# A change to a kernel

A Trainium2 kernel in Tile for eight cores. Each change is traced through the code before it is run; then its result is given, and at the end why.

## The reference

~~~python
import numpy as np
import jax
import jax.numpy as jnp
def _softmax(x, axis=-1):
    return jax.nn.softmax(x, axis=axis)
def _gelu(x):
    return jax.nn.gelu(x, approximate=True)
def _silu(x):
    return jax.nn.silu(x)
def _sigmoid(x):
    return jax.nn.sigmoid(x)
def _layernorm(x, axis=-1, eps=1e-5):
    m = jnp.mean(x, axis=axis, keepdims=True)
    v = jnp.var(x, axis=axis, keepdims=True)
    return (x - m) / jnp.sqrt(v + eps)
def _scatter_add(tgt, idx, src, axis=0):
    return tgt.at[idx].add(src)
def _segment_sum(src, seg, n):
    return jax.ops.segment_sum(src, seg, n)
kernel_name = 'mk_conv_preact_d2_conv_nchw512_fcde54'
def setup_float32(seed: int = 0):
    np.random.seed(seed)
    _w = jnp.asarray
    def _rec_inputs():
        import jax
        import jax.numpy as jnp
        _gk = jax.random.key(0)
        x = -0.0002928 + 1 * jax.random.normal(jax.random.fold_in(_gk, 1), (8, 512, 32, 32), jnp.float32)
        return x
    x = _rec_inputs()
    def _L0_conv_setup():
        import jax, jax.numpy as jnp
        import numpy as np
        N_GROUPS = 32
        N_HEADS = 8
        GN_EPS = 1e-05
        key = jax.random.key(0)
        k1, k2, k3 = jax.random.split(key, 3)
        B, C, H, W = (8, 512, 32, 32)
        x = jax.random.normal(k1, (B, C, H, W), dtype=jnp.float32)
        gn_w = jnp.ones((C,), dtype=jnp.float32)
        gn_b = jnp.zeros((C,), dtype=jnp.float32)
        qkv_w = jax.random.normal(k2, (3 * C, C), dtype=jnp.float32) * 0.02
        qkv_b = jnp.zeros((3 * C,), dtype=jnp.float32)
        proj_w = jax.random.normal(k3, (C, C), dtype=jnp.float32) * 0.02
        proj_b = jnp.zeros((C,), dtype=jnp.float32)
        return {'x': x, 'gn_w': gn_w, 'gn_b': gn_b, 'qkv_w': qkv_w, 'qkv_b': qkv_b, 'proj_w': proj_w, 'proj_b': proj_b}
    _L0_conv_all = _L0_conv_setup()
    _L0_conv_in = {k: v for k, v in _L0_conv_all.items() if k in ('gn_w', 'gn_b', 'qkv_w', 'qkv_b', 'proj_w', 'proj_b', )}
    del _L0_conv_all
    def _L1_conv_setup():
        import jax, jax.numpy as jnp
        import numpy as np
        B, C, H, W = (4, 512, 32, 32)
        HEADS = 8
        EPS = 1e-05
        key = jax.random.key(0)
        ks = jax.random.split(key, 9)
        s = 1.0 / np.sqrt(C)
        return {'x': jax.random.normal(ks[0], (B, C, H, W), dtype=jnp.float32), 'w_q': jax.random.normal(ks[1], (C, C), dtype=jnp.float32) * s, 'w_k': jax.random.normal(ks[2], (C, C), dtype=jnp.float32) * s, 'w_v': jax.random.normal(ks[3], (C, C), dtype=jnp.float32) * s, 'w_head': jax.random.normal(ks[4], (HEADS, HEADS), dtype=jnp.float32) * (1.0 / np.sqrt(HEADS)), 'in_gamma': jnp.ones((HEADS,), dtype=jnp.float32) + 0.1 * jax.random.normal(ks[5], (HEADS,), dtype=jnp.float32), 'in_beta': 0.1 * jax.random.normal(ks[6], (HEADS,), dtype=jnp.float32), 'w_proj': jax.random.normal(ks[7], (C, C), dtype=jnp.float32) * s, 'b_proj': 0.02 * jax.random.normal(ks[8], (C,), dtype=jnp.float32)}
    _L1_conv_all = _L1_conv_setup()
    _L1_conv_in = {k: v for k, v in _L1_conv_all.items() if k in ('w_q', 'w_k', 'w_v', 'w_head', 'in_gamma', 'in_beta', 'w_proj', 'b_proj', )}
    del _L1_conv_all
    return {
        "x": x,
        "L0_conv_gn_w": _L0_conv_in["gn_w"],
        "L0_conv_gn_b": _L0_conv_in["gn_b"],
        "L0_conv_qkv_w": _L0_conv_in["qkv_w"],
        "L0_conv_qkv_b": _L0_conv_in["qkv_b"],
        "L0_conv_proj_w": _L0_conv_in["proj_w"],
        "L0_conv_proj_b": _L0_conv_in["proj_b"],
        "L1_conv_w_q": _L1_conv_in["w_q"],
        "L1_conv_w_k": _L1_conv_in["w_k"],
        "L1_conv_w_v": _L1_conv_in["w_v"],
        "L1_conv_w_head": _L1_conv_in["w_head"],
        "L1_conv_in_gamma": _L1_conv_in["in_gamma"],
        "L1_conv_in_beta": _L1_conv_in["in_beta"],
        "L1_conv_w_proj": _L1_conv_in["w_proj"],
        "L1_conv_b_proj": _L1_conv_in["b_proj"],
    }
def reference_float32(x, L0_conv_gn_w, L0_conv_gn_b, L0_conv_qkv_w, L0_conv_qkv_b, L0_conv_proj_w, L0_conv_proj_b, L1_conv_w_q, L1_conv_w_k, L1_conv_w_v, L1_conv_w_head, L1_conv_in_gamma, L1_conv_in_beta, L1_conv_w_proj, L1_conv_b_proj):
    import jax
    import jax.numpy as jnp
    def _L0_conv_ref(x, gn_w, gn_b, qkv_w, qkv_b, proj_w, proj_b):
        import jax, jax.numpy as jnp
        import numpy as np
        N_GROUPS = 32
        N_HEADS = 8
        GN_EPS = 1e-05
        b, c, h, w = x.shape
        t = h * w
        xf = x.reshape(b, c, t)
        xg = xf.reshape(b, N_GROUPS, c // N_GROUPS * t)
        mean = jnp.mean(xg, axis=-1, keepdims=True)
        var = jnp.var(xg, axis=-1, keepdims=True)
        normed = ((xg - mean) * jax.lax.rsqrt(var + GN_EPS)).reshape(b, c, t)
        normed = normed * gn_w[None, :, None] + gn_b[None, :, None]
        qkv = jnp.einsum('oc,bct->bot', qkv_w, normed) + qkv_b[None, :, None]
        q, k, v = jnp.split(qkv, 3, axis=1)
        ch = c // N_HEADS
        scale = 1.0 / np.sqrt(np.sqrt(ch)).astype(np.float32)
        q = (q * scale).reshape(b * N_HEADS, ch, t)
        k = (k * scale).reshape(b * N_HEADS, ch, t)
        v = v.reshape(b * N_HEADS, ch, t)
        weight = jnp.einsum('bct,bcs->bts', q, k)
        weight = jax.nn.softmax(weight.astype(jnp.float32), axis=-1).astype(q.dtype)
        a = jnp.einsum('bts,bcs->bct', weight, v).reshape(b, c, t)
        out = jnp.einsum('oc,bct->bot', proj_w, xf + a) + proj_b[None, :, None]
        return out.reshape(b, -1, h, w)
    def _L1_conv_ref(x, w_q, w_k, w_v, w_head, in_gamma, in_beta, w_proj, b_proj):
        import jax, jax.numpy as jnp
        import numpy as np
        B, C, H, W = (4, 512, 32, 32)
        HEADS = 8
        EPS = 1e-05
        b, c, h, w = x.shape
        heads = w_head.shape[0]
        hd = c // heads
        t = h * w
        scale = hd ** (-0.5)
        xf = x.reshape(b, c, t)
        q = jnp.einsum('oc,bct->bot', w_q, xf).reshape(b, heads, hd, t)
        k = jnp.einsum('oc,bct->bot', w_k, xf).reshape(b, heads, hd, t)
        v = jnp.einsum('oc,bct->bot', w_v, xf).reshape(b, heads, hd, t)
        attn = jnp.einsum('bhdq,bhdT->bhqT', q, k) * scale
        attn = jnp.einsum('gh,bhqT->bgqT', w_head, attn)
        attn = jax.nn.softmax(attn, axis=-1)
        mean = jnp.mean(attn, axis=(-2, -1), keepdims=True)
        var = jnp.var(attn, axis=(-2, -1), keepdims=True)
        attn = (attn - mean) / jnp.sqrt(var + EPS)
        attn = attn * in_gamma[None, :, None, None] + in_beta[None, :, None, None]
        out = jnp.einsum('bhqT,bhdT->bhqd', attn, v)
        out = out.reshape(b, t, c)
        out = out @ w_proj.T + b_proj
        return out.transpose(0, 2, 1).reshape(b, c, h, w)
    def _gn(v, G=32, eps=1e-5):
        B_, C_, H_, W_ = v.shape
        g = v.reshape(B_, G, C_ // G, H_, W_)
        m = jnp.mean(g, axis=(2, 3, 4), keepdims=True)
        s = jnp.var(g, axis=(2, 3, 4), keepdims=True)
        return ((g - m) / jnp.sqrt(s + eps)).reshape(v.shape)
    def _ln_c(v, eps=1e-6):
        m = jnp.mean(v, axis=1, keepdims=True)
        s = jnp.var(v, axis=1, keepdims=True)
        return (v - m) / jnp.sqrt(s + eps)
    def _ln_t(v, eps=1e-5):
        m = jnp.mean(v, axis=-1, keepdims=True)
        s = jnp.var(v, axis=-1, keepdims=True)
        return (v - m) / jnp.sqrt(s + eps)
    def _to_tokens(v):
        B_, C_, H_, W_ = v.shape
        return v.reshape(B_, C_, H_ * W_).transpose(0, 2, 1)
    def _from_tokens(t, like):
        B_, C_, H_, W_ = like.shape
        return t.transpose(0, 2, 1).reshape(B_, C_, H_, W_)
    x = x + _L0_conv_ref(_gn(x), L0_conv_gn_w, L0_conv_gn_b, L0_conv_qkv_w, L0_conv_qkv_b, L0_conv_proj_w, L0_conv_proj_b)
    x = x + _L1_conv_ref(_gn(x), L1_conv_w_q, L1_conv_w_k, L1_conv_w_v, L1_conv_w_head, L1_conv_in_gamma, L1_conv_in_beta, L1_conv_w_proj, L1_conv_b_proj)
    return x
def setup_inputs():
    return {k: jnp.asarray(v).astype(jnp.bfloat16) for k, v in setup_float32(0).items()}
def reference(**inputs):
    out = reference_float32(**{k: v.astype(jnp.float32) for k, v in inputs.items()})
    return jax.tree.map(lambda v: v.astype(jnp.bfloat16), out)
~~~

## The kernel

This version passes the check below. Lines that stand in the diff are not repeated here, as marked.

~~~python
from concourse import bass, mybir
from concourse.libnrt import PhysicalAddress, get_dma_mask_from_physical, logical_to_physical_core_id
F32 = mybir.dt.float32
BF = mybir.dt.bfloat16
ACTF = mybir.ActivationFunctionType
ALU = mybir.AluOpType
AX = mybir.AxisListType
PE = mybir.EngineType.PE
POOL = mybir.EngineType.Pool
P = 128
C = 512
T = 1024
H = 8
D = 64
CT = C // P
TT = T // P
def input_shard_spec():
    return {"x": (("core_a", "core_b", "hbm"), None, None, None)}
def kernel(tc, ins, outs):
    nc = tc.nc
    out = outs[0]
    x_d = ins["x"].rearrange("b (ct p) h w -> p (b ct) (h w)", p=P)
    const = tc.sbuf_pool(name="const", bufs=1)
    keep = tc.sbuf_pool(name="keep", bufs=1)
    psum = tc.psum_pool(name="psum", bufs=2)
    dram = tc.tile_pool(name="dram", bufs=1, space=bass.MemoryType.DRAM)
    with const as const, keep as keep, psum as psum, dram as dram, tc.manual_schedule(engines={PE}):
        _body(tc, nc, ins, out, x_d, const, keep, psum, dram)
def _body(tc, nc, ins, out, x_d, const, keep, psum, dram):
    mm = nc.tensor.matmul
    dve = nc.vector
    act = nc.scalar
    pool = nc.gpsimd
    def big(name="big"):
        return psum.tile([P, 1024], F32, name=name, tag="big", bufs=3)
    def small(shape, dtype=F32, name="small"):
        return psum.tile(shape, dtype, name=name, tag="small", bufs=2)
    l0_cm = tc.sbuf_pool(name="l0", bufs=1)
# ... lines 39 to 67 stand in the diff
                       pattern=[[-16, 8], [0, 16]], channel_multiplier=1)
# ... lines 69 to 163 stand in the diff
    pool.memset(v1[:, :, :, D : D + 1], 1.0)
    def qk_piece(dst, off, hp, th):
        ps = small([P, 512], name="qk_ps")
        o = off + hp
        for ct in range(CT):
            mm(ps[:], qkvT[:, ct, o * P : o * P + P], xn[:, ct, th * 512 : th * 512 + 512],
               start=ct == 0, stop=ct == CT - 1)
        dve.tensor_scalar(out=dst[:, hp, th * 512 : th * 512 + 512], in0=ps[:], scalar1=qkvb[:, o : o + 1],
                          scalar2=None, op0=ALU.add)
    def v_piece(dst, xin, w, woff, tt, eng):
        ps = small([P, 512], name="v_ps")
        for ct in range(CT):
            mm(ps[:], xin[:, ct, tt * P : tt * P + P], w[:, ct, woff : woff + 512],
               start=ct == 0, stop=ct == CT - 1)
        o = dst[:, tt, :, 0:D]
        i = ps[:].rearrange("p (h d) -> p h d", d=D)
        if eng == 0:
# ... lines 181 to 195 stand in the diff
        ps = small([P, CT, P], BF, name="at_ps")
        for ct in range(CT):
            nc.tensor.transpose(ps[:, ct, :], a_nat[:, tb, ct * P : ct * P + P], ident[:])
        dve.tensor_tensor(out=y0[:, :, tb * P : tb * P + P], in0=ps[:], in1=x1[:, :, tb * P : tb * P + P], op=ALU.add)
    def proj0(ot, th):
        ps = small([P, 512], name="pj_ps")
        sl = slice(th * 512, th * 512 + 512)
        for ct in range(CT):
            mm(ps[:], pjT[:, ct, ot * P : ot * P + P], y0[:, ct, sl], start=ct == 0, stop=ct == CT - 1)
        dve.scalar_tensor_tensor(out=xp[:, ot, sl], in0=ps[:], scalar=pb0[:, ot : ot + 1], in1=x_sb[:, ot, sl],
# ... lines 206 to 227 stand in the diff
        h = 2 * hp + hh
# ... lines 229 to 349 stand in the diff
        for t in range(TT):
            mm(st["po"][:, g, 0 : D + 1], st["e"][:, t, g, :], v2[:, t, 4 * st["grp"] + g, :], start=t == 0, stop=t == TT - 1)
    def sq1(st):
        po = st["po"]
        for g in range(4):
            for t in range(TT):
                mm(po[:, g, D + 1 : D + 2], st["e2"][:, t, g, :], ones_b[:], start=t == 0, stop=t == TT - 1)
        gs = slice(4 * st["grp"], 4 * st["grp"] + 4)
        r = st["r"]
        rr = rall1[:, gs, r]
        dve.reciprocal(out=rr, in_=po[:, :, D])
        dve.tensor_tensor(out=o_nat[:, gs, r, :], in0=po[:, :, 0:D], in1=rr.unsqueeze(2).broadcast_to([P, 4, D]), op=ALU.mult)
# ... lines 362 to 374 stand in the diff
        t = keep.tile([P, 4, 8], F32, name=f"fst{grp}")
        dve.tensor_tensor(out=t[:], in0=rall1[:, gs, :], in1=rall1[:, gs, :], op=ALU.mult)
        dve.tensor_tensor(out=t[:], in0=t[:], in1=sqall[:, gs, :], op=ALU.mult)
        p2 = keep.tile([P, 4], F32, name=f"fp2{grp}")
        dve.tensor_reduce(out=p2[:], in_=t[:], axis=AX.X, op=ALU.add)
        ps = small([P, 4], name="fs_ps")
# ... lines 381 to 387 stand in the diff
        bias = keep.tile([P, CT, 4], F32, name=f"bias{grp}")
        dve.tensor_tensor(out=bias[:], in0=ysum[:, :, gs], in1=cf[:].unsqueeze(1).broadcast_to([P, CT, 4]), op=ALU.mult)
        dve.tensor_tensor(out=bias[:], in0=bias[:], in1=pb1[:].unsqueeze(2).broadcast_to([P, CT, 4]), op=ALU.add)
        xb = keep.tile([P, CT, 4, P], BF, name=f"xb{grp}", tag="w1T1")
        for ot in range(4):
            dve.tensor_tensor(out=xb[:, ot], in0=xp[:, ot, grp * 512 : grp * 512 + 512].rearrange("p (g t) -> p g t", g=4),
                              in1=bias[:, ot, :].unsqueeze(2).broadcast_to([P, 4, P]), op=ALU.add)
        fin[grp] = (al, xb)
    oT = keep.tile([P, CT, 4, P], BF, name="oT", tag="w1T0")
    def fin_tr(grp, g):
        ps = small([P, CT, P], BF, name="ot_ps")
        on = o_nat[:, 4 * grp + g].rearrange("p r d -> p (r d)")
        for ct in range(CT):
            nc.tensor.transpose(ps[:, ct, :], on[:, ct * P : ct * P + P], ident[:])
        copy_any(oT[:, :, g, :], ps[:])
    def fin_proj(grp, ot):
        al, xb = fin[grp]
        if grp not in yo:
            yo[grp] = keep.tile([P, CT, 4, P], BF, name=f"yo{grp}", tag="w1T2")
        ps = small([P, 4, P], name="fp_ps")
        for ct in range(CT):
            mm(ps[:].rearrange("p a b -> p (a b)"), wpT[:, ct, ot * P : ot * P + P],
               oT[:, ct].rearrange("p a b -> p (a b)"), start=ct == 0, stop=ct == CT - 1)
        for g in range(4):
# ... lines 412 to 420 stand in the diff
                rank = arm.logical % 8
                base = arm.logical - rank
                phys = [logical_to_physical_core_id(base + r, arm.node_id_4, trn_type="TRN2") for r in range(8)]
                pa = PhysicalAddress.from_phys(phys[0], node_id=arm.node_id_4)
                mask = get_dma_mask_from_physical(arm.pa.phys, phys[0])
                for k in range(2):
                    cc.remote_dma(recv[k][:, rank].rearrange("p a f -> p (a f)"),
                                  yo[grp][:, 2 * k : 2 * k + 2].rearrange("p a b c -> p (a b c)"),
                                  remote_sem=cc.sems[k], pid=pa.pnc, routing_id=pa.rid, dma_engine_mask=mask)
                if rank == 0:
                    for k in range(2):
                        total = sum(bin(get_dma_mask_from_physical(ph, phys[0])).count("1") for ph in phys)
                        cc.wait_inc(cc.sems[k], total, acquire=[recv[k][:]])
        for k in range(2):
            for j in range(2):
                eng = nc.sync if j % 2 else nc.scalar
                ot = 2 * k + j
                dst = out[:, ot * P : ot * P + P].rearrange("b p h w -> p b (h w)")[:, :, grp * 512 : grp * 512 + 512]
# ... lines 439 to 462 stand in the diff
    for g in range(4):
        av1(prev, g)
    sq1(prev)
    for g in range(4):
        fin_tr(1, g)
    fin_stats(1)
    for ot in range(4):
# ... lines 470 to 474 stand in the diff
~~~

## The check

Each version is built for the chip and then run in the instruction-level simulator with its race detector on. The run must end, and the outputs must be finite and agree with the reference within bounds. A version can fail by a data race, a semaphore race, a deadlock, NaN or inf, wrong values, a read of memory that it has not written, or a refusal by the build. The simulator fills memory that was never written with NaN and refuses most reads of bytes that still belong to an earlier tile. Tile gives a tile its slot at its first write; tiles of one tag take their slots in the order in which the code first writes them, while other ready work may be reordered; a deadlock over slots is found when the kernel is built.

## Change 1, to the kernel above

~~~diff
--- before.py
+++ after.py
@@ -39,29 +39,39 @@
     l0 = l0_cm.__enter__()
     x_sb = l0.tile([P, CT, T], BF, name="x_sb")
     for ct in range(CT):
-        nc.sync.dma_start(out=x_sb[:, ct, :], in_=x_d[:, ct, :])
-    def load_nat(pl, w, n, name, eng):
-        t = pl.tile([P, n, C], BF, name=name)
-        src = w.rearrange("(n p) c -> p n c", p=P)
-        for i in range(0, n, 4):
-            eng.dma_start(out=t[:, i : i + 4, :], in_=src[:, i : i + 4, :])
-        return t
-    def colvec(w, n, name):
-        raw = const.tile([P, n], BF, name=name + "_raw")
-        nc.gpsimd.dma_start(out=raw[:], in_=w.rearrange("(n p) -> p n", p=P))
-        t = const.tile([P, n], F32, name=name)
-        pool.tensor_copy(t[:], raw[:])
-        return t
-    def rowvec(w, n, name):
-        raw = const.tile([P, n], BF, name=name + "_raw")
-        nc.gpsimd.dma_start(out=raw[:], in_=w.rearrange("(o n) -> o n", o=1).broadcast_to([P, n]))
-        t = const.tile([P, n], F32, name=name)
-        pool.tensor_copy(t[:], raw[:])
-        return t
-    ident = const.tile([P, P], BF, name="ident")
-    pool.memset(ident[:], 0.0)
-    pool.affine_select(out=ident[:], in_=ident[:], compare_op=ALU.not_equal, fill=1.0, base=0,
-                       pattern=[[-1, P]], channel_multiplier=1)
+        eng = nc.scalar if ct % 2 else nc.sync
+        eng.dma_start(out=x_sb[:, ct, :], in_=x_d[:, ct, :])
+    qkvT = l0.tile([P, CT, 3 * C], BF, name="qkvT")
+    wq = ins["L0_conv_qkv_w"]
+    for o, n in ((0, 128), (512, 128), (1024, 512), (640, 384), (128, 384)):
+        nc.sync.dma_start_transpose(out=qkvT[:, :, o : o + n], in_=wq[o : o + n, :])
+    pjT = l0.tile([P, CT, C], BF, name="pjT")
+    nc.sync.dma_start_transpose(out=pjT[:], in_=ins["L0_conv_proj_w"][:, :])
+    w1T = []
+    for k in ("L1_conv_w_q", "L1_conv_w_k", "L1_conv_w_v", "L1_conv_w_proj"):
+        t = keep.tile([P, CT, C], BF, name="T" + k, tag=f"w1T{len(w1T)}")
+        nc.sync.dma_start_transpose(out=t[:], in_=ins[k][:, :])
+        w1T.append(t)
+    cols_raw = const.tile([P, 28], BF, name="cols_raw")
+    cols = const.tile([P, 28], F32, name="cols")
+    col = {}
+    off = 0
+    for k, n in (("L0_conv_gn_w", CT), ("L0_conv_gn_b", CT), ("L0_conv_qkv_b", 12), ("L0_conv_proj_b", CT),
+                 ("L1_conv_b_proj", CT)):
+        nc.scalar.dma_start(out=cols_raw[:, off : off + n], in_=ins[k].rearrange("(n p) -> p n", p=P))
+        col[k] = cols[:, off : off + n]
+        off += n
+    rows_raw = const.tile([P, 2, H], BF, name="rows_raw")
+    rows = const.tile([P, 2, H], F32, name="rows")
+    for i, k in enumerate(("L1_conv_in_gamma", "L1_conv_in_beta")):
+        nc.scalar.dma_start(out=rows_raw[:, i, :], in_=ins[k].rearrange("(o n) -> o n", o=1).broadcast_to([P, H]))
+    gam, bet = rows[:, 0, :], rows[:, 1, :]
+    gnw, gnb, qkvb, pb0, pb1 = (col[k] for k in ("L0_conv_gn_w", "L0_conv_gn_b", "L0_conv_qkv_b", "L0_conv_proj_b",
+                                                 "L1_conv_b_proj"))
+    wcol_raw = const.tile([P, H], BF, name="wcol_raw")
+    for h in range(H):
+        src = ins["L1_conv_w_head"][:, h : h + 1].rearrange("g o -> o g").broadcast_to([16, H])
+        nc.scalar.dma_start(out=wcol_raw[16 * h : 16 * h + 16, :], in_=src)
     gmat = const.tile([P, 8, 16], F32, name="gmat")
     pool.memset(gmat[:], 1.0 / 16.0)
     pool.affine_select(out=gmat[:], in_=gmat[:], compare_op=ALU.is_ge, fill=0.0, base=0,
@@ -69,95 +79,73 @@
     pool.affine_select(out=gmat[:], in_=gmat[:], compare_op=ALU.is_ge, fill=0.0, base=15,
                        pattern=[[16, 8], [0, 16]], channel_multiplier=-1)
     gmat2 = gmat[:].rearrange("p a b -> p (a b)")
-    qkvw = load_nat(l0, ins["L0_conv_qkv_w"], 12, "qkvw", nc.scalar)
-    gnw = colvec(ins["L0_conv_gn_w"], CT, "gnw")
-    gnb = colvec(ins["L0_conv_gn_b"], CT, "gnb")
-    qkvb = colvec(ins["L0_conv_qkv_b"], 12, "qkvb")
-    pb0 = colvec(ins["L0_conv_proj_b"], CT, "pb0")
-    pjw = load_nat(l0, ins["L0_conv_proj_w"], 4, "pjw", nc.sync)
-    w1nat = [load_nat(l0, ins[k], 4, k, nc.sync)
-             for k in ("L1_conv_w_q", "L1_conv_w_k", "L1_conv_w_v", "L1_conv_w_proj")]
-    pb1 = colvec(ins["L1_conv_b_proj"], CT, "pb1")
-    gam = rowvec(ins["L1_conv_in_gamma"], H, "gam")
-    bet = rowvec(ins["L1_conv_in_beta"], H, "bet")
-    wcol_raw = const.tile([P, H], BF, name="wcol_raw")
-    for h in range(H):
-        src = ins["L1_conv_w_head"][:, h : h + 1].rearrange("g o -> o g").broadcast_to([16, H])
-        nc.gpsimd.dma_start(out=wcol_raw[16 * h : 16 * h + 16, :], in_=src, )
+    neg_half = const.tile([P, 4], F32, name="neg_half")
+    pool.memset(neg_half[:], -0.5)
+    ident = const.tile([P, P], BF, name="ident")
+    pool.memset(ident[:], 0.0)
+    pool.affine_select(out=ident[:], in_=ident[:], compare_op=ALU.not_equal, fill=1.0, base=0,
+                       pattern=[[-1, P]], channel_multiplier=1)
+    ones_f = const.tile([P, P], F32, name="ones_f")
+    pool.memset(ones_f[:], 1.0)
+    ones_b = const.tile([P, 1], BF, name="ones_b")
+    pool.memset(ones_b[:], 1.0)
+    def rpow(o):
+        n = o.shape[-1]
+        pool.tensor_tensor(out=o, in0=o, in1=neg_half[:, 0:n], op=ALU.pow)
+    def group_sums(mv, ct):
+        m, v = mv[:, ct, 0:1], mv[:, ct, 1:2]
+        dve.scalar_tensor_tensor(out=v, in0=m, scalar=m, in1=v, op0=ALU.mult, op1=ALU.add)
+    def group_mm(mv, ct):
+        ps = small([P, 2], name="gn_ps")
+        mm(ps[:], gmat2, mv[:, ct, :], start=True, stop=True)
+        return ps
+    bst = keep.tile([P, CT, 2, 6], F32, name="bst")
+    mv0 = keep.tile([P, CT, 2], F32, name="mv0")
+    nv0 = keep.tile([P, CT], F32, name="nv0")
+    g0 = keep.tile([P, CT], F32, name="g0")
+    rr0 = keep.tile([P, CT, 2], F32, name="rr0")
+    ab0 = keep.tile([P, CT, 3], F32, name="ab0")
+    xn = l0.tile([P, CT, T], BF, name="xn")
+    x1 = l0.tile([P, CT, T], BF, name="x1")
+    eps = 1e-5
+    for ct in range(CT):
+        for s in range(2):
+            dve.bn_stats(out=bst[:, ct, s, :], in_=x_sb[:, ct, s * 512 : s * 512 + 512])
+        dve.bn_aggr(out=mv0[:, ct, :], in_=bst[:, ct, :, :])
+        group_sums(mv0, ct)
+        ps = group_mm(mv0, ct)
+        m = g0[:, ct : ct + 1]
+        dve.tensor_copy(m, ps[:, 0:1])
+        nv = nv0[:, ct : ct + 1]
+        dve.scalar_tensor_tensor(out=nv, in0=m, scalar=m, in1=ps[:, 1:2], op0=ALU.mult, op1=ALU.subtract)
+        dve.tensor_scalar(out=rr0[:, ct, 0:1], in0=nv, scalar1=-1.0, scalar2=eps, op0=ALU.mult, op1=ALU.add)
+        dve.tensor_scalar(out=rr0[:, ct, 1:2], in0=nv, scalar1=-1.0 - eps, scalar2=eps * eps, op0=ALU.mult, op1=ALU.add)
+        rpow(rr0[:, ct, :])
+    dve.tensor_copy(cols[:], cols_raw[:])
+    for ct in range(CT):
+        c1 = slice(ct, ct + 1)
+        a0, b0, c0 = ab0[:, ct, 0:1], ab0[:, ct, 1:2], ab0[:, ct, 2:3]
+        dve.tensor_tensor(out=a0, in0=rr0[:, ct, 1:2], in1=gnw[:, c1], op=ALU.mult)
+        dve.scalar_tensor_tensor(out=b0, in0=a0, scalar=g0[:, c1], in1=gnb[:, c1], op0=ALU.mult, op1=ALU.subtract)
+        dve.tensor_scalar(out=b0, in0=b0, scalar1=-1.0, scalar2=None, op0=ALU.mult)
+        dve.tensor_scalar(out=xn[:, ct, :], in0=x_sb[:, ct, :], scalar1=a0, scalar2=b0, op0=ALU.mult, op1=ALU.add)
+        dve.scalar_tensor_tensor(out=c0, in0=rr0[:, ct, 0:1], scalar=g0[:, c1], in1=qkvb[:, 8 + ct : 9 + ct],
+                                 op0=ALU.mult, op1=ALU.subtract)
+        pool.tensor_scalar(out=x1[:, ct, :], in0=x_sb[:, ct, :], scalar1=rr0[:, ct, 0:1], scalar2=c0,
+                           op0=ALU.mult, op1=ALU.subtract)
+    dve.tensor_copy(rows[:], rows_raw[:])
     dmod = const.tile([P, 16], F32, name="dmod")
     dve.tensor_reduce(out=dmod[:], in_=ident[:].rearrange("p (h q) -> p q h", q=16), axis=AX.X, op=ALU.add)
     wi = const.tile([P, H, 16], BF, name="wi")
     dve.tensor_tensor(out=wi[:], in0=wcol_raw[:].unsqueeze(2).broadcast_to([P, H, 16]),
                       in1=dmod[:].unsqueeze(1).broadcast_to([P, H, 16]), op=ALU.mult)
-    ones_f = const.tile([P, P], F32, name="ones_f")
-    pool.memset(ones_f[:], 1.0)
-    ones_b = const.tile([P, 1], BF, name="ones_b")
-    pool.memset(ones_b[:], 1.0)
     evac_rr = [0]
     def copy_any(o, i):
         evac_rr[0] += 1
-        if evac_rr[0] % 2:
+        if evac_rr[0] % 8 in (1, 4, 6):
             act.copy(out=o, in_=i)
         else:
             dve.tensor_copy(o, i)
-    def transpose_w(dst, nat, n):
-        for ct in range(CT):
-            for g in range(0, n, 4):
-                ps = small([P, 4, P], BF, name="wt_ps")
-                for i in range(4):
-                    nc.tensor.transpose(ps[:, i, :], nat[:, g + i, ct * P : ct * P + P], ident[:])
-                copy_any(dst[:, ct, g * P : (g + 4) * P].rearrange("p (a b) -> p a b", b=P), ps[:])
-    neg_half = const.tile([P, 4], F32, name="neg_half")
-    pool.memset(neg_half[:], -0.5)
-    def rsqrt_eps(o, v):
-        pool.tensor_scalar(out=o[:], in0=v[:], scalar1=1e-5, scalar2=None, op0=ALU.add)
-        pool.tensor_tensor(out=o[:], in0=o[:], in1=neg_half[:], op=ALU.pow)
-    def group_stats(mv, name):
-        st = keep.tile([P, CT, 2], F32, name=name + "_st")
-        dve.tensor_copy(st[:, :, 0], mv[:, :, 0])
-        dve.tensor_tensor(out=st[:, :, 1], in0=mv[:, :, 0], in1=mv[:, :, 0], op=ALU.mult)
-        dve.tensor_tensor(out=st[:, :, 1], in0=st[:, :, 1], in1=mv[:, :, 1], op=ALU.add)
-        ps = small([P, CT, 2], name=name + "_ps")
-        mm(ps[:].rearrange("p a b -> p (a b)"), gmat2, st[:].rearrange("p a b -> p (a b)"), start=True, stop=True)
-        g = keep.tile([P, CT, 2], F32, name=name + "_g")
-        dve.tensor_copy(g[:], ps[:])
-        m = g[:, :, 0]
-        v = keep.tile([P, CT], F32, name=name + "_v")
-        dve.tensor_tensor(out=v[:], in0=m, in1=m, op=ALU.mult)
-        dve.tensor_tensor(out=v[:], in0=g[:, :, 1], in1=v[:], op=ALU.subtract)
-        r = keep.tile([P, CT], F32, name=name + "_r")
-        rsqrt_eps(r, v)
-        return m, v, r
-    bst = keep.tile([P, CT, 2, 6], F32, name="bst")
-    mv0 = keep.tile([P, CT, 2], F32, name="mv0")
-    for ct in range(CT):
-        for s in range(2):
-            dve.bn_stats(out=bst[:, ct, s, :], in_=x_sb[:, ct, s * 512 : s * 512 + 512])
-        dve.bn_aggr(out=mv0[:, ct, :], in_=bst[:, ct, :, :])
-    qkvT = l0.tile([P, CT, 3 * C], BF, name="qkvT")
-    transpose_w(qkvT, qkvw, 12)
-    m0, v0, r0 = group_stats(mv0, "gn0")
-    sm = keep.tile([P, CT], F32, name="sm")
-    dve.tensor_tensor(out=sm[:], in0=r0[:], in1=r0[:], op=ALU.mult)
-    dve.tensor_tensor(out=sm[:], in0=sm[:], in1=v0[:], op=ALU.mult)
-    rsqrt_eps(sm, sm)
-    a0 = keep.tile([P, CT], F32, name="a0")
-    dve.tensor_tensor(out=a0[:], in0=r0[:], in1=sm[:], op=ALU.mult)
-    dve.tensor_tensor(out=a0[:], in0=a0[:], in1=gnw[:], op=ALU.mult)
-    b0 = keep.tile([P, CT], F32, name="b0")
-    dve.tensor_tensor(out=b0[:], in0=a0[:], in1=m0, op=ALU.mult)
-    dve.tensor_tensor(out=b0[:], in0=gnb[:], in1=b0[:], op=ALU.subtract)
-    xn = l0.tile([P, CT, T], BF, name="xn")
-    for ct in range(CT):
-        dve.tensor_scalar(out=xn[:, ct, :], in0=x_sb[:, ct, :], scalar1=a0[:, ct : ct + 1],
-                          scalar2=b0[:, ct : ct + 1], op0=ALU.mult, op1=ALU.add)
-    c0 = keep.tile([P, CT], F32, name="c0")
-    dve.tensor_tensor(out=c0[:], in0=r0[:], in1=m0, op=ALU.mult)
-    dve.tensor_tensor(out=c0[:], in0=qkvb[:, 8:12], in1=c0[:], op=ALU.subtract)
-    x1 = l0.tile([P, CT, T], BF, name="x1")
-    for ct in range(CT):
-        pool.tensor_scalar(out=x1[:, ct, :], in0=x_sb[:, ct, :], scalar1=r0[:, ct : ct + 1],
-                           scalar2=c0[:, ct : ct + 1], op0=ALU.mult, op1=ALU.add)
     qT = l0.tile([P, CT, T], BF, name="qT")
     kT = l0.tile([P, CT, T], BF, name="kT")
     v1 = l0.tile([P, TT, H, D + 1], BF, name="v1")
@@ -181,15 +169,29 @@
             act.copy(out=o, in_=i)
         else:
             dve.tensor_copy(o, i)
-    for off, dst in ((0, qT), (4, kT)):
+    def wave(jobs, xin, evac, between=()):
+        pss = [big() for _ in jobs]
+        for ct in range(CT):
+            for (w, o), ps in zip(jobs, pss):
+                for th in range(2):
+                    mm(ps[:, th * 512 : th * 512 + 512], w[:, ct, o : o + P], xin[:, ct, th * 512 : th * 512 + 512],
+                       start=ct == 0, stop=ct == CT - 1)
+            if ct < len(between):
+                between[ct]()
+        for i, ps in enumerate(pss):
+            evac(i, ps)
+    def evac_qk0(i, ps):
+        dst, o = ((qT, 0), (kT, 4))[i]
         for th in range(2):
-            qk_piece(dst, off, 0, th)
-    for tt in range(TT):
-        v_piece(v1, xn, qkvT, 2 * C, tt, tt % 2)
+            sl = slice(th * 512, th * 512 + 512)
+            if i == 0:
+                dve.tensor_scalar(out=dst[:, 0, sl], in0=ps[:, sl], scalar1=qkvb[:, o : o + 1], scalar2=None, op0=ALU.add)
+            else:
+                act.activation(dst[:, 0, sl], ps[:, sl], ACTF.Identity, bias=qkvb[:, o : o + 1], scale=1.0)
+    wave([(qkvT, 0), (qkvT, 512)], xn, evac_qk0)
     a_nat = l0.tile([P, TT, C], BF, name="a_nat")
     rall0 = keep.tile([P, H, TT], F32, name="rall0")
     y0 = l0.tile([P, CT, T], BF, name="y0")
-    pjT = l0.tile([P, CT, C], BF, name="pjT")
     xp = keep.tile([P, CT, T], BF, name="xp")
     bst1 = keep.tile([P, CT, 2, 6], F32, name="bst1")
     def a_transpose(tb):
@@ -206,22 +208,21 @@
                                  op0=ALU.add, op1=ALU.add)
         dve.bn_stats(out=bst1[:, ot, th, :], in_=xp[:, ot, sl])
     fillers = {}
-    def add_filler(g, t, fn):
-        fillers.setdefault((g, t), []).append(fn)
+    def add_filler(g, t, fn, *args):
+        fillers.setdefault((g, t), []).append(lambda: fn(*args))
+    for tt in range(TT):
+        add_filler(0, tt // 2, v_piece, v1, xn, qkvT, 2 * C, tt, 1)
     for hp in range(1, 4):
-        for k, (off, dst, th) in enumerate(((0, qT, 0), (4, kT, 0), (4, kT, 1), (0, qT, 1))):
-            add_filler(hp - 1, 2 * k + 1, lambda dst=dst, off=off, hp=hp, th=th: qk_piece(dst, off, hp, th))
-    add_filler(3, 1, lambda: transpose_w(pjT, pjw, 4))
+        add_filler(hp - 1, 1, qk_piece, kT, 4, hp, 0)
+        add_filler(hp - 1, 2, qk_piece, kT, 4, hp, 1)
+        add_filler(hp - 1, 3, qk_piece, qT, 0, hp, 0)
+        add_filler(hp + 2, 1, qk_piece, qT, 0, hp, 1)
     for i in range(4):
-        add_filler(5, 2 * i, lambda i=i: a_transpose(i))
-        add_filler(6, 2 * i, lambda i=i: proj0(i, 0))
-    ep_cm = tc.sbuf_pool(name="ep0", bufs=2)
+        add_filler(5 + (i + 1) // 4, (i + 1) % 4, a_transpose, i)
+        add_filler(6 + (2 * i + 1) // 4, (2 * i + 1) % 4, proj0, i, 0)
+    ep_cm = tc.sbuf_pool(name="ep0", bufs=3)
     ep = ep_cm.__enter__()
     groups = [(qh, hp) for qh in range(2) for hp in range(4)]
-    prev = None
-    def av0(e, qh, h, hh, qb, po):
-        for t in range(TT):
-            mm(po[:, qb, :], e[:, t, hh, qb * P : qb * P + P], v1[:, t, h, :], start=t == 0, stop=t == TT - 1)
     def av0_piece(state, k):
         e, qh, hp = state["e"], state["qh"], state["hp"]
         hh, qb = k // 4, k % 4
@@ -229,121 +230,135 @@
         if qb == 0:
             state["po"] = small([P, 4, D + 1], name="av_ps")
         po = state["po"]
-        av0(e, qh, h, hh, qb, po)
+        for t in range(TT):
+            mm(po[:, qb, :], e[:, t, hh, qb * P : qb * P + P], v1[:, t, h, :], start=t == 0, stop=t == TT - 1)
         if qb == 3:
             r = rall0[:, h, qh * 4 : qh * 4 + 4]
             dve.reciprocal(out=r, in_=po[:, :, D])
             dve.tensor_tensor(out=a_nat[:, qh * 4 : qh * 4 + 4, h * D : h * D + D], in0=po[:, :, 0:D],
                               in1=r.unsqueeze(2).broadcast_to([P, 4, D]), op=ALU.mult)
+    avq = []
     for gi, (qh, hp) in enumerate(groups):
         e = ep.tile([P, TT, 2, 512], BF, name="e0")
-        for t in range(TT):
-            ps = big()
-            for hh in range(2):
-                pr = slice(64 * hh, 64 * hh + 64)
-                mm(ps[:, hh * 512 : hh * 512 + 512], kT[pr, hp, t * P : t * P + P], qT[pr, hp, qh * 512 : qh * 512 + 512],
-                   start=True, stop=True)
-            act.activation(e[:, t, :, :].rearrange("p a b -> p (a b)"), ps[:], ACTF.Exp, scale=0.125)
-            if prev is not None:
-                av0_piece(prev, t)
-            for fn in fillers.get((gi, t), ()):
+        for pr2 in range(4):
+            pss = [big(), big()]
+            for j in range(2):
+                t = 2 * pr2 + j
+                for hh in range(2):
+                    pr = slice(64 * hh, 64 * hh + 64)
+                    mm(pss[j][:, hh * 512 : hh * 512 + 512], kT[pr, hp, t * P : t * P + P],
+                       qT[pr, hp, qh * 512 : qh * 512 + 512], start=True, stop=True)
+                act.activation(e[:, t, :, :].rearrange("p a b -> p (a b)"), pss[j][:], ACTF.Exp, scale=0.125)
+            if gi > 0 and (gi > 1 or pr2 > 0):
+                for _ in range(2):
+                    avq.pop(0)()
+            for fn in fillers.get((gi, pr2), ()):
                 fn()
-        prev = dict(e=e, qh=qh, hp=hp)
-    for t in range(TT):
-        av0_piece(prev, t)
+        st = dict(e=e, qh=qh, hp=hp)
+        avq += [lambda st=st, k=k: av0_piece(st, k) for k in range(TT)]
+    for fn in avq:
+        fn()
     for tb in range(4, 8):
         a_transpose(tb)
+    mv1 = keep.tile([P, CT, 2], F32, name="mv1")
+    mr1 = keep.tile([P, CT, 4], F32, name="mr1")
+    sx = keep.tile([P, CT], BF, name="sx")
+    dsx = keep.tile([P, CT], F32, name="dsx")
+    l1_cm = tc.sbuf_pool(name="l1", bufs=1)
+    def gn1_head(ot):
+        dve.bn_aggr(out=mv1[:, ot, :], in_=bst1[:, ot, :, :])
+        dve.tensor_copy(dsx[:, ot : ot + 1], mv1[:, ot, 0:1])
+        group_sums(mv1, ot)
+    def gn1_tail(ot):
+        ps = group_mm(mv1, ot)
+        m, r, b, nv = (mr1[:, ot, k : k + 1] for k in range(4))
+        dve.tensor_copy(m, ps[:, 0:1])
+        dve.scalar_tensor_tensor(out=nv, in0=m, scalar=m, in1=ps[:, 1:2], op0=ALU.mult, op1=ALU.subtract)
+        dve.tensor_scalar(out=r, in0=nv, scalar1=-1.0, scalar2=eps, op0=ALU.mult, op1=ALU.add)
+        rpow(r)
+        dve.scalar_tensor_tensor(out=b, in0=m, scalar=-1.0, in1=r, op0=ALU.mult, op1=ALU.mult)
+        dve.tensor_scalar(out=x2[:, ot, :], in0=xp[:, ot, :], scalar1=r, scalar2=b, op0=ALU.mult, op1=ALU.add)
+        dve.scalar_tensor_tensor(out=dsx[:, ot : ot + 1], in0=dsx[:, ot : ot + 1], scalar=r, in1=b,
+                                 op0=ALU.mult, op1=ALU.add)
+        dve.tensor_scalar(out=sx[:, ot : ot + 1], in0=dsx[:, ot : ot + 1], scalar1=float(T), scalar2=None, op0=ALU.mult)
+    x2 = keep.tile([P, CT, T], BF, name="x2", tag="x2o")
     for ot in range(4):
         proj0(ot, 1)
+        gn1_head(ot)
+        if ot >= 2:
+            gn1_tail(ot - 2)
     ep_cm.__exit__(None, None, None)
-    w1T = [keep.tile([P, CT, C], BF, name=f"w1T{i}", tag=f"w1T{i}") for i in range(4)]
-    for i in range(4):
-        transpose_w(w1T[i], w1nat[i], 4)
-    mv1 = keep.tile([P, CT, 2], F32, name="mv1")
-    for ct in range(CT):
-        dve.bn_aggr(out=mv1[:, ct, :], in_=bst1[:, ct, :, :])
-    m1, _, r1 = group_stats(mv1, "gn1")
-    b1 = keep.tile([P, CT], F32, name="b1")
-    dve.tensor_tensor(out=b1[:], in0=r1[:], in1=m1, op=ALU.mult)
-    dve.tensor_scalar(out=b1[:], in0=b1[:], scalar1=-1.0, scalar2=None, op0=ALU.mult)
     l0_cm.__exit__(None, None, None)
-    l1_cm = tc.sbuf_pool(name="l1", bufs=1)
     l1 = l1_cm.__enter__()
-    x2 = l1.tile([P, CT, T], BF, name="x2", tag="x2o")
-    for ct in range(CT):
-        dve.tensor_scalar(out=x2[:, ct, :], in0=xp[:, ct, :], scalar1=r1[:, ct : ct + 1],
-                          scalar2=b1[:, ct : ct + 1], op0=ALU.mult, op1=ALU.add)
-    qbd = l1.tile([P, CT, 8, 8, 2, 16], BF, name="qbd")
-    pool.memset(qbd[0:64, :, :, :, 1, :], 0.0)
-    pool.memset(qbd[64:128, :, :, :, 0, :], 0.0)
+    q2 = l1.tile([P, CT, T], BF, name="q2")
     k2 = l1.tile([P, CT, T], BF, name="k2")
     v2 = l1.tile([P, TT, H, D + 1], BF, name="v2")
     pool.memset(v2[:, :, :, D : D + 1], 1.0)
-    for j in range(4):
-        for th in range(2):
-            ps = small([P, 512], name="k2_ps")
+    w1jobs = [(k2, 1, 0), (q2, 0, 0), (k2, 1, 1), (q2, 0, 1), (k2, 1, 2), (q2, 0, 2), (k2, 1, 3), (q2, 0, 3)]
+    def wave1(js, between=()):
+        def evac(i, ps):
+            dst, _, j = js[i]
+            if i % 2:
+                act.copy(out=dst[:, j, :], in_=ps[:])
+            else:
+                dve.tensor_copy(dst[:, j, :], ps[:])
+        wave([(w1T[w], j * P) for _, w, j in js], x2, evac, between)
+    wave1(w1jobs[0:3], [lambda: gn1_tail(2), lambda: gn1_tail(3)])
+    for a in range(3, 8):
+        wave1(w1jobs[a : a + 1])
+    wpT = w1T[3]
+    ysum = keep.tile([P, CT, H], F32, name="ysum")
+    def ysum_piece():
+        vs_ps = small([P, H], name="vs_ps")
+        for hh in range(2):
+            for g in range(H):
+                for ct in range(CT):
+                    mm(vs_ps[64 * hh : 64 * hh + 64, g : g + 1], w1T[2][:, ct, g * D : g * D + D], sx[:, ct : ct + 1],
+                       start=ct == 0, stop=ct == CT - 1)
+        vs = keep.tile([P, H], BF, name="vs")
+        dve.tensor_copy(vs[:], vs_ps[:])
+        ys_ps = small([P, CT, H], name="ys_ps")
+        for ot in range(4):
             for ct in range(CT):
-                mm(ps[:], w1T[1][:, ct, j * P : j * P + P], x2[:, ct, th * 512 : th * 512 + 512],
-                   start=ct == 0, stop=ct == CT - 1)
-            act.copy(out=k2[:, j, th * 512 : th * 512 + 512], in_=ps[:])
-        ps = big()
-        for th in range(2):
-            for ct in range(CT):
-                mm(ps[:, th * 512 : th * 512 + 512], w1T[0][:, ct, j * P : j * P + P], x2[:, ct, th * 512 : th * 512 + 512],
-                   start=ct == 0, stop=ct == CT - 1)
-        for hh in range(2):
-            pr = slice(64 * hh, 64 * hh + 64)
-            dve.tensor_copy(qbd[pr, j, :, :, hh, :], ps[pr, :].rearrange("p (hi lo r) -> p r hi lo", lo=16, r=8))
-    for tt in range(TT):
-        v_piece(v2, x2, w1T[2], 0, tt, tt % 2)
-    wpT = w1T[3]
-    sx = keep.tile([P, CT], BF, name="sx")
-    dsx = keep.tile([P, CT], F32, name="dsx")
-    dve.tensor_tensor(out=dsx[:], in0=mv1[:, :, 0], in1=m1, op=ALU.subtract)
-    dve.scalar_tensor_tensor(out=sx[:], in0=dsx[:], scalar=float(T), in1=r1[:], op0=ALU.mult, op1=ALU.mult)
-    vs_ps = small([P, H], name="vs_ps")
-    for hh in range(2):
-        for g in range(H):
-            for ct in range(CT):
-                mm(vs_ps[64 * hh : 64 * hh + 64, g : g + 1], w1T[2][:, ct, g * D : g * D + D], sx[:, ct : ct + 1],
-                   start=ct == 0, stop=ct == CT - 1)
-    vs = keep.tile([P, H], BF, name="vs")
-    dve.tensor_copy(vs[:], vs_ps[:])
-    ysum = keep.tile([P, CT, H], F32, name="ysum")
-    ys_ps = small([P, CT, H], name="ys_ps")
-    for ot in range(4):
-        for ct in range(CT):
-            mm(ys_ps[:, ot, :], wpT[:, ct, ot * P : ot * P + P], vs[:], start=ct == 0, stop=ct == CT - 1)
-    dve.tensor_copy(ysum[:], ys_ps[:])
+                mm(ys_ps[:, ot, :], wpT[:, ct, ot * P : ot * P + P], vs[:], start=ct == 0, stop=ct == CT - 1)
+        dve.tensor_copy(ysum[:], ys_ps[:])
     s_keep = l1.tile([P, 4, 8, T], BF, name="s_keep")
-    o_nat = l1.tile([P, H, 8, D], BF, name="o_nat", tag="x2o")
+    o_nat = keep.tile([P, H, 8, D], BF, name="o_nat", tag="x2o")
     rall1 = keep.tile([P, H, 8], F32, name="rall1")
     sqall = keep.tile([P, H, 8], F32, name="sqall")
     sp_cm = tc.sbuf_pool(name="sp", bufs=2)
     sp = sp_cm.__enter__()
+    sn_cm = tc.sbuf_pool(name="sn", bufs=4)
+    sn = sn_cm.__enter__()
     ep1_cm = tc.sbuf_pool(name="ep1", bufs=2)
     ep1 = ep1_cm.__enter__()
     s_of = {}
-    def s_piece(r, hi):
+    def s_piece(r, hp):
         if r not in s_of:
             s_of[r] = s_keep[:, r] if r < 4 else sp.tile([P, 8, T], BF, name="s_tmp")
-        ps = big()
+        pss = [big(), big()]
         for th in range(2):
-            for j in range(4):
-                mm(ps[32 * j : 32 * j + 32, th * 512 : th * 512 + 512], qbd[:, j, r, hi, :, :].rearrange("p a b -> p (a b)"),
-                   k2[:, j, th * 512 : th * 512 + 512], start=True, stop=True, tile_position=(0, 32 * j))
-        copy_any(s_of[r][:, hi, :], ps[:])
+            for hh in range(2):
+                pr = slice(64 * hh, 64 * hh + 64)
+                mm(pss[hh][:, th * 512 : th * 512 + 512], q2[pr, hp, r::8], k2[pr, hp, th * 512 : th * 512 + 512],
+                   start=True, stop=True)
+        nat = sn.tile([P, 2, T], BF, name="s_nat")
+        for hh in range(2):
+            copy_any(nat[:, hh, :], pss[hh][:])
+            h = 2 * hp + hh
+            nc.sync.dma_start(out=s_of[r][16 * h : 16 * h + 16, :, :],
+                              in_=nat[:, hh, :])
     def mix_piece(e, r, grp, tp):
         ps = big()
-        psv = ps[:].rearrange("p (t g q) -> p t g q", t=2, g=4)
+        psv = ps[:].rearrange("p (t g lo hi) -> p t g lo hi", t=2, g=4, hi=8)
         for t in range(2):
             for hi in range(8):
-                mm(psv[:, t, :, hi * 16 : hi * 16 + 16], s_of[r][:, hi, (2 * tp + t) * P : (2 * tp + t) * P + P],
+                mm(psv[:, t, :, :, hi], s_of[r][:, hi, (2 * tp + t) * P : (2 * tp + t) * P + P],
                    wi[:, 4 * grp : 4 * grp + 4, :], start=True, stop=True)
         act.activation(e[:, 2 * tp : 2 * tp + 2, :, :].rearrange("p t g q -> p (t g q)"), ps[:], ACTF.Exp, scale=0.125)
-    def sq_piece(e, e2, half):
+    def sq_piece(e, e2, half, eng):
         s = slice(4 * half, 4 * half + 4)
-        dve.tensor_tensor(out=e2[:, s], in0=e[:, s], in1=e[:, s], op=ALU.mult)
+        eng.tensor_tensor(out=e2[:, s], in0=e[:, s], in1=e[:, s], op=ALU.mult)
     def av1(st, g):
         if "po" not in st:
             st["po"] = small([P, 4, D + 2], name="av1_ps")
@@ -362,13 +377,13 @@
         dve.tensor_copy(sqall[:, gs, r], po[:, :, D + 1])
     units = [(r, g) for r in (4, 5, 6, 7) for g in (0, 1)] + [(r, 0) for r in range(4)] + [(r, 1) for r in range(4)]
     s_sched = {}
-    for i in range(8):
-        r, g = units[i]
-        nr = r + 1 if r < 7 else 0
-        s_sched[i] = [(nr, 4 * g + k) for k in range(4)]
-    for i in range(8, 11):
-        s_sched[i] = [(units[i][0] + 1, k) for k in range(8)]
+    s_list = [(r, hp) for r in (0, 6, 7, 1, 2, 3) for hp in range(4)]
+    n_of = [2] * 8 + [3, 3, 2]
+    for i, n in enumerate(n_of):
+        s_sched[i] = s_list[:n]
+        s_list = s_list[n:]
     fin = {}
+    recvs = []
     yo = {}
     def fin_stats(grp):
         gs = slice(4 * grp, 4 * grp + 4)
@@ -381,7 +396,8 @@
         mm(ps[:], ones_f[:], p2[:], start=True, stop=True)
         al = keep.tile([P, 4], F32, name=f"al{grp}")
         dve.tensor_scalar(out=al[:], in0=ps[:], scalar1=1.0 / (T * T), scalar2=-1.0 / (T * T), op0=ALU.mult, op1=ALU.add)
-        rsqrt_eps(al, al)
+        dve.tensor_scalar(out=al[:], in0=al[:], scalar1=eps, scalar2=None, op0=ALU.add)
+        rpow(al[:])
         dve.tensor_tensor(out=al[:], in0=al[:], in1=gam[:, gs], op=ALU.mult)
         cf = keep.tile([P, 4], F32, name=f"cf{grp}")
         dve.scalar_tensor_tensor(out=cf[:], in0=al[:], scalar=-1.0 / T, in1=bet[:, gs], op0=ALU.mult, op1=ALU.add)
@@ -412,9 +428,11 @@
             dve.scalar_tensor_tensor(out=yo[grp][:, ot, g, :], in0=ps[:, g, :], scalar=al[:, g : g + 1], in1=xb[:, ot, g, :],
                                      op0=ALU.mult, op1=ALU.add)
     def send(grp):
-        recv = [sp.tile([P, 8, 2, 512], BF, name=f"recv{grp}{k}", tag="s_tmp") for k in range(2)]
-        for t in recv:
-            pool.memset(t[:], 0.0)
+        if not recvs:
+            recvs.extend(sp.tile([P, 8, 2, 512], BF, name=f"recv{k}", tag="s_tmp") for k in range(2))
+            for q in recvs:
+                pool.memset(q[:], 0.0)
+        recv = recvs
         with tc.collective(replica_groups=[list(range(8))], shared_outs=[t[:] for t in recv], sems=2,
                            alternate_barrier_sems=True) as cc:
             for arm in tc.SwitchCoreId([POOL], n=256):
@@ -439,24 +457,32 @@
                 eng.dma_start(out=dst, in_=recv[k][:, :, j, :])
     tail = {13: [lambda: fin_stats(0)] + [lambda g=g: fin_tr(0, g) for g in range(4)],
             14: [lambda ot=ot: fin_proj(0, ot) for ot in range(4)] + [lambda: send(0)]}
-    for hi in range(8):
-        s_piece(4, hi)
+    for hp in range(4):
+        s_piece(4, hp)
+        if hp < 2:
+            for tt in range(2):
+                v_piece(v2, x2, w1T[2], 0, 2 * hp + tt, tt % 2)
+    for hp in range(4):
+        s_piece(5, hp)
+        v_piece(v2, x2, w1T[2], 0, 4 + hp, hp % 2)
     prev = None
     for i, (r, grp) in enumerate(units):
         e = ep1.tile([P, TT, 4, P], BF, name="e1")
         e2 = ep1.tile([P, TT, 4, P], BF, name="e2")
-        ss = s_sched.get(i, [])
+        ss = list(s_sched.get(i, []))
         for tp in range(4):
             mix_piece(e, r, grp, tp)
             if tp % 2 == 1:
-                sq_piece(e, e2, tp // 2)
-            n = len(ss) // 4
-            for a in ss[tp * n : tp * n + n]:
-                s_piece(*a)
+                sq_piece(e, e2, tp // 2, pool if tp == 1 and ss else dve)
+            if ss and tp in (0, 2) or len(ss) > (tp < 2):
+                s_piece(*ss.pop(0))
             if prev is not None:
                 av1(prev, tp)
+        assert not ss
         if prev is not None:
             sq1(prev)
+        if i == 1:
+            ysum_piece()
         for fn in tail.get(i, ()):
             fn()
         prev = dict(e=e, e2=e2, r=r, grp=grp)
@@ -470,5 +496,6 @@
         fin_proj(1, ot)
     send(1)
     ep1_cm.__exit__(None, None, None)
+    sn_cm.__exit__(None, None, None)
     sp_cm.__exit__(None, None, None)
     l1_cm.__exit__(None, None, None)
~~~

### Trace

1. The hunks, in order.
 - Loads: `x_sb` goes over two queues. Weights arrive by `dma_start_transpose` on `nc.sync` into `qkvT`, `pjT` and `w1T0..3`. Vectors load into `cols_raw`, `rows_raw` and `wcol_raw` on `nc.scalar`.
 - First norm: per-`ct` statistics, `rpow`, and `a0/b0/c0` in `ab0`.
 - `wave`: several "big" PSUM tiles are filled together.
 - Layer 0 loop: `ep0` has 3 buffers, with an `avq` queue and new filler slots.
 - Second norm: `gn1_head/gn1_tail`. `x2` and `o_nat` move to `keep`, tag "x2o".
 - Layer 1: `q2` replaces `qbd`, `s_piece` goes through `sn` and a DMA, and `mix_piece` columns are reordered.
 - Schedule: `s_list`, `sq_piece` partly on Pool, `ysum_piece` at i=1, and `recvs` shared by both sends.

2. Transposed loads. The row ranges 0–128, 512–640, 1024–1536, 640–1024 and 128–512 cover all 1536 rows. Dtype is BF and row counts are multiples of 16, going DRAM to SBUF on an HWDGE queue. Could two transposing streams overlap and corrupt? The Trainium skill (DMA: Bandwidth & Descriptors) warns about streams on different queues; every transpose here is on `nc.sync`. For `out[p, ct, j] = w[j, ct*128+p]`, the blocked 3-D output is the natural reading. The builder's own definition is not printed.

3. Vectors. The widths are 4+4+12+4+4 = 28, equal to `cols`. `dve.tensor_copy(cols[:], cols_raw[:])` stands before the first `gnw`, `gnb` or `qkvb` read, and `rows` is copied before `fin_stats`. `neg_half` is memset before `rpow`, whose slices are 2, 1 and 4 wide.

4. First norm algebra. `group_sums` gives E[x²]. `nv = m*m - E2 = -v`. `rr0[0] = v+eps`. `rr0[1] = v(1+eps)+eps²`, and the old product under the root was (v+eps)(v/(v+eps)+eps), the same. `b0 = -(a0*m - gnb)`. `c0 = r*m - qkvb`, then `x1 = x*r - c0`. All signs agree with the removed code. Pool touches only SBUF here, and each DVE op has at most one PSUM tensor.

5. PSUM. "big" is 3×2 banks and "small" 2×1, 8 in all. `wave` with 3 jobs takes all three big tiles; each `th` half is its own bank, so interleaved accumulation groups do not clear each other's bits. `gn1_tail` inside it uses "small". After ct=0, `gn1_tail(2)` is issued, and after ct=1 `gn1_tail(3)`; ct=2 reads `x2[:,2]` only afterwards. `x2[:,0]` and `x2[:,1]` come from the proj loop at ot=2 and 3. No cycle on PE.

6. Layer 0 queue. After gi=0 there are 8 entries. gi=1 pops 6, leaving 2+8=10; each later group pops 8, so 10 remain at the end and are drained. Does `e0` run out of slots? At gi=3 the first write needs e(0), whose last two pieces are popped at gi=2, pr2=0. Three buffers suffice, and the same lag holds at gi=7.

7. Fillers. `v_piece` tt 0–7 all run in gi=0, before the first av at gi=1. `kT` hp and the first half of `qT` are written in gi=hp-1; the second half is at gi=hp+2, needed at gi=4+hp. `a_transpose(0)` sits at (5,1); group 3's last pieces k6, k7 are popped at (5,0), so `a_nat[:,0..3]` is complete. `a_transpose(3)` is at (6,0) and the first `proj0` at (6,1). One `po` plus one filler at a time fit the two small slots.

8. Second norm. `dsx = mean*r + b` equals (mean-m)*r; times T this is the old `sx`. `gn1_head(ot)` follows `proj0(ot,1)`, and the half 0 of `bst1` was written in gi 6 and 7.

9. Score layout. `q2[pr, hp, r::8]` has 128 tokens 8i+r as stationary columns. The two `hh` matmuls use different row tiles, but write separate tiles `pss[hh]`, so no bank is shared. The DMA takes `nat` [128,1024] into [16,8,1024]: source partition i goes to (i//8, i%8). So lo=i//8, hi=i%8, and `psv[:, t, :, :, hi]` over "(t g lo hi)" puts lo at column lo*8+hi = i, with 1024/(2·4·8)=16 for lo. The destination moves over partitions in dim 0 alone. Are unequal shapes accepted? Counts and innermost run match; no printed line rejects it, though the builder is not shown.

10. Schedule. r=4 and 5 fill both `s_tmp` slots. i=0,1 make r=0 (in `s_keep`); i=2,3 make r=6, whose slot r=4 was read last at i=1; i=4,5 make r=7 after r=5 ended at i=3. r=6 is read at i=4 and r=7 at i=6. r=1 is made at 6,7 and read at 9; r=2 ends at i=9 and is read at 10; r=3 ends at 10 and is read at 11. With 3 entries, pops fall at tp 0, 1, 2; with 2, at tp 0, 2. `assert not ss` holds; 16+8=24 entries.

11. Tag reuse. `x2`'s last reader is `v_piece` tt=7, before the units; `o_nat` is first written at i=1. `v2` tt 0–7 is complete before `av1`. `ysum_piece` reads `w1T[2]` and `w1T[3]` at i=1, with no `po` held after `sq1`; `oT`, `xb` and `yo` replace weights at i=13 or later, and `w1T3` is not replaced.

12. Space in layer 1. l1: 8192+8192+8320+65536 = 90240. sp 32768, sn 16384, ep1 32768: 172160. keep large: 16384+8192+8192 = 32768, total 204928. Small keep tiles come to about 2240 and const about 1984 with 32-byte padding: 209152. The Trainium skill (SBUF) gives about 208 KiB usable, so about 3,700 remain. Layer 0: 82048+49152 = 131200 plus about 37000, well inside.

13. Shared `recvs`. The second `send` drops its memset, which had ordered the new tile after the first output DMAs. Can a peer's second remote write land while rank 0 still stores the first result? The second collective names `shared_outs=[t[:] for t in recv]` on the very tiles those DMAs read, so the dependency tracking covers that declaration, and peers wait on the ready signals. All eight `rank` slices are rewritten, so stale data cannot remain on rank 0; other ranks keep zeros. The pool tag still has two tiles, after r=6 and r=7 ended.

14. Pool `sq_piece` is an SBUF multiply with tile-tracked operands. The pool exits are in stack order: ep1, sn, sp, l1.

15. Nothing printed leads to a failure. The riskiest accesses are the repartitioning DMA, closed by the matching "(t g lo hi)" order, and the reused `recvs`, closed by `shared_outs`. Remaining doubt lies with builder acceptance and the margin of about 3,700 bytes. The forecast is a pass.

Verdict before the run: it passes the check (chance of passing: 77 in 100).

### Result

The version passed the check.

## Why change 1 passed

A near version produced NaN or inf:

~~~text
concourse.bass_interp.WorkerFailure: Worker process crashed during simulation: 1 (exit code 1), 2 (exit code 1), 3 (exit code 1), 4 (exit code 1), 5 (exit code 1), 6 (exit code 1), 7 (exit code 1), 8 (exit code 1)
Worker 1 raised bass_rust.NonfiniteError: at_ps_798 has 8192 nan elements, 12.5%
(The other workers' errors are in this exception's `raised`, and on stderr.)
~~~

From that version to this one:

~~~diff
--- before.py
+++ after.py
@@ -219,6 +219,6 @@
         add_filler(hp + 2, 1, qk_piece, qT, 0, hp, 1)
     for i in range(4):
-        add_filler(4 + (i + 2) // 4, (i + 2) % 4, a_transpose, i)
-        add_filler(5 + (2 * i + 2) // 4, (2 * i + 2) % 4, proj0, i, 0)
+        add_filler(5 + (i + 1) // 4, (i + 1) % 4, a_transpose, i)
+        add_filler(6 + (2 * i + 1) // 4, (2 * i + 1) % 4, proj0, i, 0)
     ep_cm = tc.sbuf_pool(name="ep0", bufs=3)
     ep = ep_cm.__enter__()
~~~

The easiest place to break is the order between the `avq` pops and the `a_transpose` fillers. `a_nat` has no initial fill; each column block is written only at `if qb == 3`, and the scheduler orders a read only after writes already issued in the code.

The queue lags by two pieces. Group 3 (qh 0, hp 3) has k0 and k1 popped at (4,1), k2 and k3 at (4,2), k4 and k5 at (4,3), and k6 and k7 at (5,0). Head 7's 64 columns for token blocks 0 to 3 are therefore written at (5,0).

`add_filler(5 + (i + 1) // 4, (i + 1) % 4, a_transpose, i)` puts the transposes at (5,1), (5,2), (5,3) and (6,0), all later. `proj0(i, 0)` follows from (6,1).

The near version put `a_transpose(0)` at (4,2). Pops precede fillers in a slot, so head 6 was complete there and head 7 was not. The missing share is 64 of 512 columns, 12.5%, and 64 × 128 = 8192 elements of `at_ps`, exactly what the message reports. The rule comes from the code's issue order together with the simulator's NaN fill. On a chip that version would read whatever the bytes held (not run).

The trace in hindsight. The forecast was right. Step 7 decided it: it put "k6, k7" at (5,0) and `a_transpose(0)` at (5,1). The recount agrees, and the near version's message confirms it. Step 6's count of 10 entries after each later group also recounts. The sums of step 12 recount too: 204928 + 2240 + 1984 = 209152, leaving about 3,700 bytes of about 208 KiB.

Steps 2, 9 and 13 leaned on builder behaviour that is not printed: the blocked transpose, the unequal-shape DMA, and the ordering of the reused `recvs`. The pass settles that the build accepts the first two and that the detector reports nothing for the third. It settles nothing about a chip. Step 15 named other accesses as riskiest, though step 7 had already closed this one.

To carry over. When producers are popped from a lagging queue and consumers sit in fixed loop slots, compute the slot of the last producing piece, and check that every consumer is issued after it.
